# A change to a kernel

A Trainium2 kernel in Tile. Each change is traced through the code before it is run; then its result is given, and at the end why.

## The inputs

From the reference program:

~~~python
kernel_name = 'mk_pixart_seq_d1_seqx_r2_87c654'
~~~

The reference program's inputs, by name, type and shape:

~~~text
x: float32 [16, 224, 512]
cond_1024: float32 [16, 512]
ctx_1024: float32 [16, 750, 512]
L0_xcond_W_mod: float32 [512, 3072]
L0_xcond_b_mod: float32 [3072]
L0_xcond_W_qkv: float32 [512, 1536]
L0_xcond_b_qkv: float32 [1536]
L0_xcond_W_proj: float32 [512, 512]
L0_xcond_b_proj: float32 [512]
L0_xcond_W_qc: float32 [512, 512]
L0_xcond_b_qc: float32 [512]
L0_xcond_W_kvc: float32 [512, 1024]
L0_xcond_b_kvc: float32 [1024]
L0_xcond_W_cproj: float32 [512, 512]
L0_xcond_b_cproj: float32 [512]
L0_xcond_W_mlp1: float32 [512, 2048]
L0_xcond_b_mlp1: float32 [2048]
L0_xcond_W_mlp2: float32 [2048, 512]
L0_xcond_b_mlp2: float32 [512]
~~~

## The kernel

This version passes the check below. Parts that the changes do not touch are left out, as marked.

~~~python
from contextlib import ExitStack
import concourse.bass as bass
import concourse.tile as tile
from concourse import mybir
from concourse.masks import make_identity
from concourse._compat import with_exitstack
F32 = mybir.dt.float32
AF = mybir.ActivationFunctionType
ALU = mybir.AluOpType
AX = mybir.AxisListType
PSUM = bass.MemoryType.PSUM
EPS = 1e-6
# ... lines 13 to 36 left out
):
    nc = tc.nc
    B, N, H = x.shape
    S = context.shape[1]
    MLP = w_mlp1.shape[1]
    P = 128
    NH = 16
    HD = H // NH
    KC = H // P
    NF = MLP // P
    HG = P // HD
    TP = 112
    TC = N // TP
    CP = 125
    CC = S // CP
    CH = CC // 2
    PB = 2
    NP = B // PB
# ... lines 55 to 60 stand in the diff
    small = ctx.enter_context(tc.tile_pool(name="small", bufs=4))
    dram = ctx.enter_context(tc.tile_pool(name="dram", bufs=1, space=bass.MemoryType.DRAM))
    ident = const.tile([P, P], F32, name="ident")
    make_identity(nc, ident)
    eps = const.tile([P, 1], F32, name="eps")
    nc.gpsimd.memset(eps, EPS)
    neghalf = const.tile([P, 4], F32, name="neghalf")
    nc.gpsimd.memset(neghalf, -0.5)
    ones = const.tile([P, P], F32, name="ones")
    nc.gpsimd.memset(ones, 1.0)
    nms = []
    for i in range(3):
        t = const.tile([TP, TC, HG, HD], F32, name=f"nm{i}")
        nc.gpsimd.memset(t, 0.0)
        nms.append(t)
    o_mod, o_qkv = 0, 6 * KC
    o_qc = o_qkv + 3 * KC
    o_kvc = o_qc + KC
    o_mlp = o_kvc + 2 * KC
    nbias = o_mlp + NF
    brow = const.tile([nbias, P], F32, name="brow")
    for off, vec in ((o_mod, b_mod), (o_qkv, b_qkv), (o_qc, b_qc), (o_kvc, b_kvc), (o_mlp, b_mlp1)):
        rows = vec.shape[0] // P
        nc.scalar.dma_start(out=brow[off : off + rows, :], in_=vec.rearrange("(r p) -> r p", p=P))
    bcol = const.tile([P, nbias], F32, name="bcol")
    def bias_rows(pool, vec, rows, name):
        t = pool.tile([rows, vec.shape[0]], F32, name=name, bufs=1)
# ... lines 88 to 106 stand in the diff
        return tc.keep_in_program_order(nc.tensor.matmul(*args, **kw))
    def turn(*args):
        return tc.keep_in_program_order(nc.tensor.transpose(*args))
    class Norm:
        def __init__(self, outs, ins, rows):
            self.outs, self.ins, self.rows = outs, ins, rows
            self.mv = small.tile([P, 4, 2], F32, name="mv", bufs=6)
        def stats(self, i):
            r = self.rows
            st = small.tile([P, 6], F32, name="stats")
            nc.vector.bn_stats(st[:r], self.ins[i])
            nc.vector.bn_aggr(self.mv[:r, i, :], st[:r])
        def apply(self):
            r, n = self.rows, len(self.ins)
            rstd = small.tile([P, 4], F32, name="rstd")
            nb = small.tile([P, 4], F32, name="nb")
            nc.gpsimd.tensor_tensor(rstd[:r, :n], self.mv[:r, :n, 1], eps[:r].to_broadcast([r, n]), ALU.add)
            nc.gpsimd.tensor_tensor(rstd[:r, :n], rstd[:r, :n], neghalf[:r, :n], ALU.pow)
            for i in range(n):
                nc.gpsimd.tensor_scalar(
                    nb[:r, i : i + 1], self.mv[:r, i, 0:1], rstd[:r, i : i + 1], -1.0, ALU.mult, ALU.mult
                )
                nc.gpsimd.tensor_scalar(
                    self.outs[i], self.ins[i], rstd[:r, i : i + 1], nb[:r, i : i + 1], ALU.mult, ALU.add
                )
        def all(self):
# ... lines 133 to 215 stand in the diff
            ALU.mult, ALU.add,
        )
    def transpose_pair(pool, psum, xn, p, i_shift, i_scale, k):
        ps = psum.tile([P, 512], F32, name="mm")
        for t in range(PT):
            turn(ps[:, t * TP : (t + 1) * TP], xn[t // TC][:, t % TC, k * P : (k + 1) * P], ident[:TP, :TP])
        xt = pool.tile([P, PN], F32, name="xt", bufs=2 * KC)
        for j in range(PB):
            modulate(ps[:, j * N : (j + 1) * N], xt[:, j * N : (j + 1) * N], PB * p + j, k, i_shift, i_scale)
        return xt
    def max_rows(pool, psum, nm):
        ps = psum.tile([P, 512], F32, name="mm")
        for c in range(TC):
            turn(ps[:, c * TP : (c + 1) * TP], nm[:, c].rearrange("p s d -> p (s d)"), ident[:TP, :TP])
        row = pool.tile([P, N], F32, name="mrow", bufs=2)
        nc.vector.tensor_copy(row, ps[:, :N])
        return row
    def weights_t(pool, psum, row, q_ap, k_ap, chunks, rows, bufs):
        st = psum.tile([P, HG, 512], F32, name="sc")
# ... lines 235 to 242 left out
        for j, kc in enumerate(chunks):
# ... lines 244 to 248 left out
        pt = pool.tile([rows, HG, n * N], F32, name="pt", bufs=bufs)
        nc.scalar.activation(pt, st[:rows, :, : n * N], AF.Exp)
        return pt
    def values(o, pt, v_ap, chunks, rows, first, last):
        for j, kc in enumerate(chunks):
            for what in range(2):
                for s in range(HG):
                    lhs = v_ap(s, kc) if what == 0 else ones[:rows, :HD]
                    mm(
                        o[s * HD : (s + 1) * HD, what * N : (what + 1) * N], lhs,
                        pt[:, s, j * N : (j + 1) * N],
# ... lines 260 to 262 left out
    def normalize(pool, o, dst):
        rinv = pool.tile([P, N], F32, name="rinv", bufs=1)
        nc.vector.reciprocal(rinv, o[:, N : 2 * N])
        nc.vector.tensor_tensor(dst, o[:, :N], rinv, ALU.mult)
    def value_bias(pool, psum, w, vec, o_v, name):
        t = bias_rows(pool, vec, TP, name)
        ps = psum.tile([P, 512], F32, name="mm")
        for g in range(KC):
            rep = small.tile([P, TP], F32, name="rep", bufs=2)
            nc.vector.tensor_copy(rep, bcol[:, o_v + g : o_v + g + 1].to_broadcast([P, TP]))
            mm(ps[:TP, :H], rep, w[:, g, :], start=(g == 0), stop=(g == KC - 1))
        nc.vector.tensor_tensor(t, ps[:TP, :H], t, ALU.add)
        return t
# ... lines 276 to 292 stand in the diff
        xts = {}
        xns = {}
        norms = {}
        gate = {}
        def project_qk(p, m):
# ... lines 298 to 304 stand in the diff
            bm = bcol[:, o_qkv + m : o_qkv + m + 1]
            if m < KC:
                nc.vector.tensor_scalar(t, ps[:, :PN], bm, SCALE, ALU.add, ALU.mult)
            else:
                nc.scalar.activation(t, ps[:, :PN], AF.Identity, bias=bm)
            qk[p, m] = t
        def project_v(p, c):
# ... lines 312 to 318 stand in the diff
            nc.scalar.copy(t, ps[:TP, :H])
            vs[p, c] = t
        def fetch(p):
            for b in range(PB * p, PB * (p + 1)):
                xs[b] = load_x(sa, tokens(x, b), 6)
        def norm_begin(p):
            for b in range(PB * p, PB * (p + 1)):
                xns[b] = sa.tile([TP, TC, H], F32, name="xn", bufs=PB)
                norms[b] = Norm(
                    [xns[b][:, c, :] for c in range(TC)], [xs[b][:, c, :] for c in range(TC)], TP
                )
        def turn_x(p, k):
            xts.setdefault(p, []).append(
                transpose_pair(
                    sa, ps_mm, [xns[PB * p + j] for j in range(PB)], p, i_shift_a, i_scale_a, k
                )
            )
# ... lines 336 to 343 stand in the diff
        def at_slot(p, u, slot, f):
            if p < NP:
                plan.setdefault((p, u, slot), []).append(f)
# ... lines 347 to 356 stand in the diff
                    at_slot(p, 0, 0, lambda n=n: fetch(n))
                at_slot(p, 1, 0, lambda n=n: norm_begin(n))
                for t in range(PT):
                    at_slot(
                        p, 1 + t // 2, t % 2, lambda n=n, t=t: norms[PB * n + t // TC].stats(t % TC)
                    )
                for j in range(PB):
                    at_slot(p, 1 + j, 1, lambda n=n, j=j: norms[PB * n + j].apply())
                for k in range(KC):
                    at_slot(p, 4 + k // 3, 1 - k // 3, lambda n=n, k=k: turn_x(n, k))
                for t in range(PT):
                    at_slot(p, 5 + t // 2, t % 2, lambda n=n, t=t: project_v(n, t))
                at_slot(p, 7, 0, lambda n=n: project_qk(n, 0))
                at_slot(p, 7, 1, lambda n=n: project_qk(n, KC))
        def self_scores(p, g, j, nm):
            sc = ps_s.tile([P, HG, 512], F32, name="sc")
            for c in range(TC):
                for s in range(HG):
                    r = slice(s * HD, (s + 1) * HD)
                    lo = j * N + c * TP
# ... lines 377 to 380 left out
            nc.vector.tensor_reduce(
                nm[:, :, :, 0].rearrange("p c s -> p s c"),
                sc[:TP, :, : TC * N].rearrange("p s (c t) -> p s c t", c=TC),
                AX.X, ALU.max, negate=True,
            )
        def self_weights(p, g, j, row):
            return weights_t(
                sa, ps_s, row,
                lambda s: qk[p, g][s * HD : (s + 1) * HD, j * N : (j + 1) * N],
                lambda s, kc: qk[p, KC + g][
                    s * HD : (s + 1) * HD, j * N + kc * TP : j * N + (kc + 1) * TP
                ],
                range(TC), TP, 2,
            )
        def self_values(p, g, j, pt):
            o = ps_o.tile([P, 512], F32, name="o")
            values(
                o, pt, lambda s, kc: vs[p, j * TC + kc][:, (g * HG + s) * HD : (g * HG + s + 1) * HD],
                range(TC), TP, True, True,
            )
            if g == 0 and j == 0:
                at[p] = []
# ... lines 403 to 412 stand in the diff
        project_qk(0, KC)
        for t in range(PT):
            project_v(0, t)
        bproj = value_bias(sa, ps_mm, wproj, b_proj, o_qkv + 2 * KC, "bproj")
        units = [(p, g, j) for p in range(NP) for g in range(KC) for j in range(PB)]
        was = None
        for i, (p, g, j) in enumerate(units):
            u = g * PB + j
            nm = nms[i % 3]
            self_scores(p, g, j, nm)
            run(plan, (p, u, 0))
            if was:
                pt = self_weights(*was, row)
            row = max_rows(sa, ps_mm, nm)
            run(plan, (p, u, 1))
# ... lines 428 to 447 stand in the diff
        kt = {}
# ... lines 449 to 464 stand in the diff
            lo = (c % CH) * CP
# ... lines 466 to 495 stand in the diff
            xns[b] = ca.tile([TP, TC, H], F32, name="xn", bufs=1)
            norms[b] = Norm(
                [xns[b][:, c, :] for c in range(TC)], [xs[b][:, c, :] for c in range(TC)], TP
            )
        def turn_x(b, k):
            if k == 0:
                xt[b] = ca.tile([P, KC, N], F32, name="xt", bufs=2)
            ps = ps_mm.tile([P, 512], F32, name="mm")
            for i in range(2):
                for c in range(TC):
                    lo = i * N + c * TP
                    turn(ps[:, lo : lo + TP], xns[b][:, c, (k + i) * P : (k + i + 1) * P], ident[:TP, :TP])
            nc.scalar.copy(xt[b][:, k : k + 2, :], ps[:, : 2 * N].rearrange("p (k t) -> p k t", k=2))
        def project_q(b, m):
            ps = ps_mm.tile([P, 512], F32, name="mm")
            for k in range(KC):
                mm(
                    ps[:, :N], wqc[:, k, m * P : (m + 1) * P], xt[b][:, k, :],
                    start=(k == 0), stop=(k == KC - 1),
                )
# ... lines 516 to 580 stand in the diff
            def __init__(self, b, g, row):
                self.u, self.row, self.pts = (b, g), row, {}
            def weights(self, n):
                self.pts[n] = cross_weights_t(*self.u, n, self.row)
            def values(self, n):
                if n == 0:
                    self.o = ps_o.tile([P, 512], F32, name="o")
                cross_values(*self.u, n, self.o, self.pts.pop(n))
                if n == CH - 1:
                    b, g = self.u
# ... lines 591 to 616 stand in the diff
        late = None
        for i, (b, g) in enumerate(units):
            part = small.tile([TP, TC, HG, 2], F32, name="part")
            cross_max(b, g, 0, 0, part)
            run(plan, (b, g, 0))
            if late:
                late.weights(0)
# ... lines 624 to 626 left out
            if late:
                late.weights(1)
                late.values(0)
            cross_max(b, g, 1, 0, part)
            run(plan, (b, g, 3))
            if late:
                late.weights(2)
                late.values(1)
            cross_max(b, g, 1, 1, part)
# ... lines 636 to 712 stand in the diff
    "L0_xcond_W_proj", "L0_xcond_b_proj", "L0_xcond_W_qc", "L0_xcond_b_qc",
    "L0_xcond_W_kvc", "L0_xcond_b_kvc", "L0_xcond_W_cproj", "L0_xcond_b_cproj",
    "L0_xcond_W_mlp1", "L0_xcond_b_mlp1", "L0_xcond_W_mlp2", "L0_xcond_b_mlp2",
]
_OUTS = [((16, 224, 512), "float32")]
def kernel(**inputs):
# ... lines 719 to 725 left out
    for name in _INS:
        a = _np.ascontiguousarray(inputs[name])
        arrays[f"in_{name}_dram"] = a
        args.append(nc.dram_tensor(f"in_{name}_dram", a.shape, _mybir.dt.from_np(a.dtype), kind="ExternalInput").ap())
    for i, (shape, dtype) in enumerate(_OUTS):
        dt = _mybir.dt.from_np(_np.dtype(dtype))
        args.append(nc.dram_tensor(f"out_{i}_dram", shape, dt, kind="ExternalOutput").ap())
# ... lines 733 to 737 left out
~~~

## The check

Each version is built for the chip and then run in the instruction-level simulator with its race detector on. The run must end, and the outputs must be finite and agree with the reference within bounds. A version can fail by a data race, a semaphore race, a deadlock, NaN or inf, wrong values, a read of memory that it has not written, or a refusal by the build. The simulator fills memory that was never written with NaN and refuses most reads of bytes that still belong to an earlier tile. Tile gives a tile its slot at its first write; tiles of one tag take their slots in the order in which the code first writes them, while other ready work may be reordered; a deadlock over slots is found when the kernel is built.

## Change 1, to the kernel above

~~~diff
--- before.py
+++ after.py
@@ -55,6 +55,11 @@
     PT = PB * TC
     HS = CH * CP
     PN = PB * N
+    GB = 4
+    NG = B // GB
+    GT = GB * N
+    GC = GT // P
+    HT = GT // 2
     SCALE = float(HD) ** -0.5
     assert N == TC * TP and S == CC * CP and PN <= 512 and TC * N <= 512
     const = ctx.enter_context(tc.tile_pool(name="const", bufs=1))
@@ -88,19 +93,19 @@
         nc.scalar.dma_start(out=t, in_=vec.partition_broadcast(rows))
         return t
     mod_t = const.tile([P, 4 * KC, B], F32, name="mod_t")
-    gates = const.tile([B, 2, H], F32, name="gates")
     i_shift_a, i_scale_a, i_shift_m, i_scale_m = 0, KC, 2 * KC, 3 * KC
     x_self = [dram.tile([TP, TC, H], F32, name=f"x_self{b}") for b in range(B)]
-    x_cross = [dram.tile([TP, TC, H], F32, name=f"x_cross{b}") for b in range(B)]
+    x_cross = [dram.tile([GT, H], F32, name=f"x_cross{q}") for q in range(NG)]
+    gate_d = [dram.tile([B, H], F32, name=f"gate_d{i}") for i in range(2)]
     def load_x(pool, src, bufs):
         t = pool.tile([TP, TC, H], F32, name="x", bufs=bufs)
         nc.sync.dma_start(out=t, in_=src)
         return t
     def tokens(dram_x, b):
         return dram_x[b].rearrange("(c p) d -> p c d", p=TP)
-    def load_w(pool, w, name):
+    def load_w(pool, w, name, bufs=1):
         kc = w.shape[0] // P
-        t = pool.tile([P, kc, w.shape[1]], F32, name=name, bufs=1)
+        t = pool.tile([P, kc, w.shape[1]], F32, name=name, bufs=bufs)
         nc.sync.dma_start(out=t, in_=w.rearrange("(k p) n -> p k n", p=P))
         return t
     def mm(*args, **kw):
@@ -133,83 +138,85 @@
             for i in range(len(self.ins)):
                 self.stats(i)
             self.apply()
-    def gate_rows(pool, psum, which, b):
-        sel = small.tile([B, TP], F32, name="sel", bufs=2)
-        nc.vector.tensor_copy(sel, ident[:B, b : b + 1].to_broadcast([B, TP]))
-        ps = psum.tile([P, 512], F32, name="mm")
-        mm(ps[:TP, :H], sel, gates[:, which, :], start=True, stop=True)
-        g = pool.tile([TP, H], F32, name="gate", bufs=2)
-        nc.scalar.copy(g, ps[:TP, :H])
+    def gate_rows(pool, which, lo, n):
+        g = pool.tile([n, H], F32, name="gate", bufs=3)
+        at = lo
+        while at < lo + n:
+            b = at // N
+            to = min((b + 1) * N, lo + n)
+            nc.sync.dma_start(out=g[at - lo : to - lo, :], in_=gate_d[which][b].partition_broadcast(to - at))
+            at = to
         return g
     def add_to_x(pool, ps, x_ap, bias, gate):
-        t = pool.tile([TP, H], F32, name="upd", bufs=2)
+        r = ps.shape[0]
+        t = pool.tile([r, H], F32, name="upd", bufs=2)
         nc.vector.tensor_tensor(t, ps, bias, ALU.add)
         if gate is not None:
             nc.gpsimd.tensor_tensor(t, t, gate, ALU.mult)
         nc.gpsimd.tensor_tensor(x_ap, x_ap, t, ALU.add)
-    def project_heads(psum, a_t, w, lo):
-        ps = psum.tile([P, 512], F32, name="mm")
+    def project_heads(ps, a_t, w, lo):
         for g in range(KC):
             mm(ps[:TP, :H], a_t[g][:, lo : lo + TP], w[:, g, :], start=(g == 0), stop=(g == KC - 1))
         return ps[:TP, :H]
-    cross_weights = ExitStack()
     self_pools = ExitStack()
     ws = self_pools.enter_context(tc.tile_pool(name="w_self", bufs=1))
     sa = self_pools.enter_context(tc.tile_pool(name="sa", bufs=3))
+    mod_pool = ExitStack()
+    mp = mod_pool.enter_context(tc.tile_pool(name="mod", bufs=2, side="right"))
+    attention_psum = ExitStack()
+    ps_s = attention_psum.enter_context(tc.tile_pool(name="at_s", bufs=1, space=PSUM))
+    ps_mm = attention_psum.enter_context(tc.tile_pool(name="at_mm", bufs=3, space=PSUM))
+    ps_o = attention_psum.enter_context(tc.tile_pool(name="at_o", bufs=1, space=PSUM))
     xs = {}
-    with tc.tile_pool(name="mod", bufs=2, side="right") as mp, tc.tile_pool(name="mod_ps", bufs=2, space=PSUM) as mps:
-        c_in = mp.tile([B, H], F32, name="c_in", bufs=1)
-        nc.scalar.dma_start(out=c_in, in_=cond)
-        bg = mp.tile([B, 2, H], F32, name="bg", bufs=1)
-        for i in range(2):
-            lo = (2 + 3 * i) * H
-            nc.scalar.dma_start(out=bg[:, i, :], in_=b_mod[lo : lo + H].partition_broadcast(B))
-        w_part = []
-        for i in range(6):
-            wt = mp.tile([P, KC, H], F32, name="w_mod", bufs=5)
-            nc.sync.dma_start(
-                out=wt, in_=w_mod[:, i * H : (i + 1) * H].rearrange("(k p) n -> p k n", p=P)
-            )
-            w_part.append(wt)
-            if i == 2:
-                for b in range(PB):
-                    xs[b] = load_x(sa, tokens(x, b), 6)
-        c_act = mp.tile([B, H], F32, name="c_act", bufs=1)
-        nc.scalar.activation(c_act, c_in, AF.Silu)
-        ps = mps.tile([P, 512], F32, name="tr")
-        nc.tensor.transpose(ps[:, :nbias], brow, ident[:nbias, :nbias])
-        nc.vector.tensor_copy(bcol, ps[:, :nbias])
-        for i in (1, 4):
-            sl = bcol[:, o_mod + i * KC : o_mod + (i + 1) * KC]
-            nc.vector.tensor_scalar(sl, sl, 1.0, None, ALU.add)
-        c_t = mp.tile([P, KC, B], F32, name="c_t", bufs=1)
-        ps = mps.tile([P, 512], F32, name="tr")
-        for k in range(KC):
-            nc.tensor.transpose(ps[:, k * B : (k + 1) * B], c_act[:, k * P : (k + 1) * P], ident[:B, :B])
-        nc.vector.tensor_copy(c_t.rearrange("p k b -> p (k b)"), ps[:, : KC * B])
-        for i in range(6):
-            ps = mps.tile([P, 512], F32, name="mod_mm")
-            if i % 3 == 2:
+    w_part = {}
+    def load_part(i):
+        w_part[i] = load_w(mp, w_mod[:, i * H : (i + 1) * H], "w_mod", 2)
+    c_in = mp.tile([B, H], F32, name="c_in", bufs=1)
+    nc.scalar.dma_start(out=c_in, in_=cond)
+    load_part(0)
+    for b in range(PB):
+        xs[b] = load_x(sa, tokens(x, b), 6)
+    load_part(1)
+    wq, wk, wv = (load_w(ws, w_qkv[:, i * H : (i + 1) * H], f"wqkv{i}") for i in range(3))
+    bg = mp.tile([B, 2, H], F32, name="bg", bufs=1)
+    for i in range(2):
+        lo = (2 + 3 * i) * H
+        nc.scalar.dma_start(out=bg[:, i, :], in_=b_mod[lo : lo + H].partition_broadcast(B))
+    c_act = mp.tile([B, H], F32, name="c_act", bufs=1)
+    nc.scalar.activation(c_act, c_in, AF.Silu)
+    c_t = mp.tile([P, KC, B], F32, name="c_t", bufs=1)
+    ps = ps_mm.tile([P, 512], F32, name="mm")
+    for k in range(KC):
+        turn(ps[:, k * B : (k + 1) * B], c_act[:, k * P : (k + 1) * P], ident[:B, :B])
+    nc.vector.tensor_copy(c_t.rearrange("p k b -> p (k b)"), ps[:, : KC * B])
+    ps = ps_mm.tile([P, 512], F32, name="mm")
+    turn(ps[:, :nbias], brow, ident[:nbias, :nbias])
+    nc.vector.tensor_copy(bcol, ps[:, :nbias])
+    for i in (1, 4):
+        sl = bcol[:, o_mod + i * KC : o_mod + (i + 1) * KC]
+        nc.vector.tensor_scalar(sl, sl, 1.0, None, ALU.add)
+    def make_part(i):
+        w = w_part[i]
+        ps = ps_mm.tile([P, 512], F32, name="mm")
+        if i % 3 == 2:
+            for k in range(KC):
+                mm(ps[:B, :H], c_t[:, k, :], w[:, k, :], start=(k == 0), stop=(k == KC - 1))
+            g = mp.tile([B, H], F32, name="gates", bufs=1)
+            nc.vector.tensor_tensor(g, ps[:B, :H], bg[:, i // 3, :], ALU.add)
+            nc.sync.dma_start(out=gate_d[i // 3], in_=g)
+        else:
+            slot = (i // 3) * 2 + i % 3
+            for m in range(KC):
                 for k in range(KC):
-                    nc.tensor.matmul(
-                        ps[:B, :H], c_t[:, k, :], w_part[i][:, k, :], start=(k == 0), stop=(k == KC - 1)
+                    mm(
+                        ps[:, m * B : (m + 1) * B], w[:, k, m * P : (m + 1) * P], c_t[:, k, :],
+                        start=(k == 0), stop=(k == KC - 1),
                     )
-                nc.vector.tensor_tensor(gates[:, i // 3, :], ps[:B, :H], bg[:, i // 3, :], ALU.add)
-            else:
-                slot = (i // 3) * 2 + i % 3
-                for m in range(KC):
-                    for k in range(KC):
-                        nc.tensor.matmul(
-                            ps[:, m * B : (m + 1) * B],
-                            w_part[i][:, k, m * P : (m + 1) * P],
-                            c_t[:, k, :],
-                            start=(k == 0), stop=(k == KC - 1),
-                        )
-                for m in range(KC):
-                    nc.vector.tensor_scalar(
-                        mod_t[:, slot * KC + m, :], ps[:, m * B : (m + 1) * B],
-                        bcol[:, o_mod + i * KC + m : o_mod + i * KC + m + 1], None, ALU.add,
-                    )
+            for m in range(KC):
+                nc.vector.tensor_scalar(
+                    mod_t[:, slot * KC + m, :], ps[:, m * B : (m + 1) * B],
+                    bcol[:, o_mod + i * KC + m : o_mod + i * KC + m + 1], None, ALU.add,
+                )
     def modulate(psum_ap, dst, b, k, i_shift, i_scale):
         nc.vector.tensor_scalar(
             dst, psum_ap, mod_t[:, i_scale + k, b : b + 1], mod_t[:, i_shift + k, b : b + 1],
@@ -276,17 +283,28 @@
     def run(plan, key):
         for f in plan.pop(key, ()):
             f()
-    with (
-        tc.tile_pool(name="sa_s", bufs=1, space=PSUM) as ps_s,
-        tc.tile_pool(name="sa_mm", bufs=3, space=PSUM) as ps_mm,
-        tc.tile_pool(name="sa_o", bufs=1, space=PSUM) as ps_o,
-    ):
-        wc_pool = cross_weights.enter_context(tc.tile_pool(name="w_cross", bufs=1, side="right"))
-        wqkv = load_w(ws, w_qkv, "wqkv")
-        wproj = load_w(ws, w_proj, "wproj")
-        wqc = load_w(wc_pool, w_qc, "wqc")
-        wkvc = load_w(wc_pool, w_kvc, "wkvc")
-        wcproj = load_w(wc_pool, w_cproj, "wcproj")
+    cx = {}
+    cnorms = {}
+    def load_ctx(b, hf):
+        for c in range(hf * CH, (hf + 1) * CH):
+            t = cw["cx"].tile([CP, H], F32, name="cx")
+            nc.sync.dma_start(out=t, in_=context[b, c * CP : (c + 1) * CP, :])
+            cx[b, c] = t
+        ts = [cx[b, c] for c in range(hf * CH, (hf + 1) * CH)]
+        cnorms[b, hf] = Norm(ts, ts, CP)
+    cross_weights = ExitStack()
+    context_pools = ExitStack()
+    cw = {}
+    def load_cross():
+        mod_pool.close()
+        p = cross_weights.enter_context(tc.tile_pool(name="w_cross", bufs=1, side="right"))
+        cw["qc"] = load_w(p, w_qc, "wqc")
+        cw["proj"] = load_w(p, w_cproj, "wcproj")
+        cw["mx"] = cross_weights.enter_context(tc.tile_pool(name="mx", bufs=4, side="right"))
+        p = context_pools.enter_context(tc.tile_pool(name="w_kv", bufs=1, side="right"))
+        cw["k"], cw["v"] = (load_w(p, w_kvc[:, i * H : (i + 1) * H], f"wkvc{i}") for i in range(2))
+        cw["cx"] = context_pools.enter_context(tc.tile_pool(name="cx", bufs=2 * CH, side="right"))
+    if True:
         qk = {}
         vs = {}
         at = {}
@@ -298,7 +316,7 @@
             ps = ps_mm.tile([P, 512], F32, name="mm")
             for k in range(KC):
                 mm(
-                    ps[:, :PN], wqkv[:, k, m * P : (m + 1) * P], xts[p][k],
+                    ps[:, :PN], (wq, wk)[m // KC][:, k, (m % KC) * P : (m % KC + 1) * P], xts[p][k],
                     start=(k == 0), stop=(k == KC - 1),
                 )
             t = sa.tile([P, PN], F32, name="qk", bufs=6)
@@ -312,7 +330,7 @@
             ps = ps_mm.tile([P, 512], F32, name="mm")
             for k in range(KC):
                 mm(
-                    ps[:TP, :H], xts[p][k][:, c * TP : (c + 1) * TP], wqkv[:, k, 2 * H : 3 * H],
+                    ps[:TP, :H], xts[p][k][:, c * TP : (c + 1) * TP], wv[:, k, :],
                     start=(k == 0), stop=(k == KC - 1),
                 )
             t = sa.tile([TP, H], F32, name="v", bufs=2 * PT)
@@ -336,8 +354,8 @@
         def project(p, t):
             b, c = PB * p + t // TC, t % TC
             if c == 0:
-                gate[b] = gate_rows(sa, ps_mm, 0, b)
-            add_to_x(sa, project_heads(ps_mm, at[p], wproj, t * TP), xs[b][:, c, :], bproj, gate[b])
+                gate[b] = gate_rows(sa, 0, b * N, TP)
+            add_to_x(sa, project_heads(ps_mm.tile([P, 512], F32, name="mm"), at[p], wproj, t * TP), xs[b][:, c, :], bproj, gate[b])
             if c == TC - 1:
                 nc.sync.dma_start(out=x_self[b], in_=xs[b])
         plan = {}
@@ -347,10 +365,21 @@
         for p in range(NP):
             for g in range(1, KC):
                 at_slot(p, 2 * g - 2, 0, lambda p=p, g=g: project_qk(p, g))
-                at_slot(p, 2 * g - 2, 1, lambda p=p, g=g: project_qk(p, KC + g))
+                at_slot(
+                    p, 2 * g - 2 + (p == NP - 1), 1 - (p == NP - 1), lambda p=p, g=g: project_qk(p, KC + g)
+                )
             if p:
                 for t in range(PT):
-                    at_slot(p, 1 + t // 2 * 2, t % 2, lambda p=p, t=t: project(p - 1, t))
+                    u, slot = (1 + t // 2 * 2, t % 2) if p < NP - 1 else ((3, 1), (5, 1), (6, 0), (7, 0))[t]
+                    at_slot(p, u, slot, lambda p=p, t=t: project(p - 1, t))
+            else:
+                at_slot(p, 1, 0, lambda: make_part(2))
+                at_slot(p, 1, 1, lambda: make_part(3))
+                at_slot(p, 1, 1, lambda: load_part(4))
+                at_slot(p, 1, 1, lambda: load_part(5))
+                at_slot(p, 3, 0, lambda: make_part(4))
+                at_slot(p, 3, 1, lambda: make_part(5))
+                at_slot(p, 3, 1, load_cross)
             n = p + 1
             if n < NP:
                 if n > 1:
@@ -403,10 +432,15 @@
             if j == 0:
                 at[p].append(sa.tile([P, PN], F32, name="at", bufs=KC + 2))
             normalize(sa, o, at[p][g][:, j * N : (j + 1) * N])
-        fetch(1)
         norm_begin(0)
         for j in range(PB):
             norms[j].all()
+        make_part(0)
+        make_part(1)
+        load_part(2)
+        load_part(3)
+        fetch(1)
+        wproj = load_w(ws, w_proj, "wproj")
         for k in range(KC):
             turn_x(0, k)
         project_qk(0, 0)
@@ -428,20 +462,59 @@
             if was:
                 self_values(*was, pt)
             was = (p, g, j)
+            if i == len(units) - 4:
+                for hf in range(2):
+                    load_ctx(0, hf)
+                    cnorms[0, hf].all()
         self_values(*was, self_weights(*was, row))
         for t in range(PT):
             project(NP - 1, t)
         assert not plan
     self_pools.close()
-    with (
-        tc.tile_pool(name="ca", bufs=2) as ca,
-        tc.tile_pool(name="ca_s", bufs=1, space=PSUM) as ps_s,
-        tc.tile_pool(name="ca_mm", bufs=3, space=PSUM) as ps_mm,
-        tc.tile_pool(name="ca_o", bufs=1, space=PSUM) as ps_o,
-    ):
+    mlp_in = ExitStack()
+    mlp = {}
+    mx = {}
+    def mlp_begin():
+        context_pools.close()
+        p = mlp_in.enter_context(tc.tile_pool(name="ml_in", bufs=1, side="right", reuse_waits="tile"))
+        mlp["in"] = p
+        mlp["w1"] = [load_w(p, w_mlp1[:, i * H : (i + 1) * H], f"w1_{i}") for i in range(MLP // H)]
+    def mlp_load(i):
+        q, c = divmod(i, GC)
+        mx[i] = cw["mx"].tile([P, H], F32, name="mx")
+        nc.sync.dma_start(out=mx[i], in_=x_cross[q][c * P : (c + 1) * P, :])
+    def mlp_norm(i):
+        Norm([mx[i]], [mx[i]], P).all()
+    def mlp_turn(psum, i):
+        q, c = divmod(i, GC)
+        if c == 0:
+            mlp["xt"] = [mlp["in"].tile([P, GT], F32, name=f"mxt{k}") for k in range(KC)]
+        xn = mx.pop(i)
+        ps = psum.tile([P, 512], F32, name="mm")
+        for k in range(KC):
+            turn(ps[:, k * P : (k + 1) * P], xn[:, k * P : (k + 1) * P], ident)
+        lo, hi = c * P, (c + 1) * P
+        while lo < hi:
+            b = lo // N
+            to = min((b + 1) * N, hi)
+            for k in range(KC):
+                at = (k - c) * P
+                modulate(
+                    ps[:, at + lo : at + to], mlp["xt"][k][:, lo:to], q * GB + b, k, i_shift_m, i_scale_m
+                )
+            lo = to
+    def mlp_1(ps, m, half):
+        w, lo = mlp["w1"][m // KC], (m % KC) * P
+        for k in range(KC):
+            mm(
+                ps[:, :HT], w[:, k, lo : lo + P], mlp["xt"][k][:, half * HT : (half + 1) * HT],
+                start=(k == 0), stop=(k == KC - 1),
+            )
+    wqc, wcproj, wkc, wvc = cw["qc"], cw["proj"], cw["k"], cw["v"]
+    cxt_pool = context_pools.enter_context(tc.tile_pool(name="cxt", bufs=4, side="right", reuse_waits="tile"))
+    with tc.tile_pool(name="ca", bufs=2, reuse_waits="tile") as ca:
         xs = {}
         xns = {}
-        cx = {}
         cxt = {}
         xt = {}
         qt = {}
@@ -449,16 +522,9 @@
         vt = {}
         at = {}
         norms = {}
-        def load_ctx(b, hf):
-            for c in range(hf * CH, (hf + 1) * CH):
-                t = ca.tile([CP, H], F32, name="cx", bufs=2 * CH)
-                nc.sync.dma_start(out=t, in_=context[b, c * CP : (c + 1) * CP, :])
-                cx[b, c] = t
-            ts = [cx[b, c] for c in range(hf * CH, (hf + 1) * CH)]
-            norms[b, hf] = Norm(ts, ts, CP)
         def turn_ctx(b, c):
             if c % CH == 0:
-                cxt[b, c // CH] = ca.tile([P, KC, HS], F32, name="cxt", bufs=2)
+                cxt[b, c // CH] = cxt_pool.tile([P, KC, HS], F32, name="cxt")
             ps = ps_mm.tile([P, 512], F32, name="mm")
             for k in range(KC):
                 turn(ps[:, k * CP : (k + 1) * CP], cx[b, c][:, k * P : (k + 1) * P], ident[:CP, :CP])
@@ -466,30 +532,29 @@
             nc.scalar.copy(
                 cxt[b, c // CH][:, :, lo : lo + CP], ps[:, : KC * CP].rearrange("p (k t) -> p k t", k=KC)
             )
-        def project_k(b, hf, m):
-            if hf == 0 and m == 0:
-                kt[b] = ca.tile([P, KC, S], F32, name="kt", bufs=2)
+        def project_k(b, m, hf):
+            if hf == 0:
+                kt[b, m] = ca.tile([P, S], F32, name="kt", bufs=3)
             ps = ps_mm.tile([P, 512], F32, name="mm")
             for k in range(KC):
                 mm(
-                    ps[:, :HS], wkvc[:, k, m * P : (m + 1) * P], cxt[b, hf][:, k, :],
+                    ps[:, :HS], wkc[:, k, m * P : (m + 1) * P], cxt[b, hf][:, k, :],
                     start=(k == 0), stop=(k == KC - 1),
                 )
             nc.scalar.activation(
-                kt[b][:, m, hf * HS : (hf + 1) * HS], ps[:, :HS], AF.Identity,
+                kt[b, m][:, hf * HS : (hf + 1) * HS], ps[:, :HS], AF.Identity,
                 bias=bcol[:, o_kvc + m : o_kvc + m + 1],
             )
         def project_v(b, c):
-            if c == 0:
-                vt[b] = ca.tile([CP, CC, H], F32, name="vt", bufs=2)
+            vt[b, c] = ca.tile([CP, H], F32, name="vt", bufs=2 * CC)
             ps = ps_mm.tile([P, 512], F32, name="mm")
             lo = (c % CH) * CP
             for k in range(KC):
                 mm(
-                    ps[:CP, :H], cxt[b, c // CH][:, k, lo : lo + CP], wkvc[:, k, H : 2 * H],
+                    ps[:CP, :H], cxt[b, c // CH][:, k, lo : lo + CP], wvc[:, k, :],
                     start=(k == 0), stop=(k == KC - 1),
                 )
-            nc.scalar.copy(vt[b][:, c, :], ps[:CP, :H])
+            nc.scalar.copy(vt[b, c], ps[:CP, :H])
         def fetch(b):
             xs[b] = load_x(ca, x_self[b], 4)
         def norm_begin(b):
@@ -516,65 +581,81 @@
             t = ca.tile([P, N], F32, name="qt", bufs=3)
             nc.vector.tensor_scalar(t, ps[:, :N], bcol[:, o_qc + m : o_qc + m + 1], SCALE, ALU.add, ALU.mult)
             qt[b, m] = t
-        def project(b, c):
-            add_to_x(ca, project_heads(ps_mm, at[b], wcproj, c * TP), xs[b][:, c, :], bcproj, None)
+        def project(b, c, ps=None):
+            if ps is None:
+                ps = ps_mm.tile([P, 512], F32, name="mm")
+            add_to_x(ca, project_heads(ps, at[b], wcproj, c * TP), xs[b][:, c, :], bcproj, None)
             if c == TC - 1:
-                nc.sync.dma_start(out=x_cross[b], in_=xs[b])
+                lo = b % GB * N
+                nc.sync.dma_start(
+                    out=x_cross[b // GB][lo : lo + N, :].rearrange("(c p) d -> p c d", p=TP), in_=xs[b]
+                )
         plan = {}
         def at_slot(b, g, slot, f):
             plan.setdefault((b, g, slot), []).append(f)
         for b in range(B):
-            for g in range(1, KC):
-                at_slot(b, g - 1, (0, 4, 4)[g - 1], lambda b=b, g=g: project_q(b, g))
+            n = b + 1
+            for g in range(KC):
+                f, m = (b, g + 1) if g < KC - 1 else (n, 0)
+                if f < B:
+                    for hf in range(2):
+                        at_slot(b, g, 2 * hf, lambda f=f, m=m, hf=hf: project_k(f, m, hf))
+                    at_slot(b, g, 4, lambda f=f, m=m: project_q(f, m))
             if b:
                 at_slot(b, 1, 3, lambda b=b: project(b - 1, 0))
-                at_slot(b, 2, 0, lambda b=b: project(b - 1, 1))
-            n = b + 1
+                at_slot(b, 2, 4, lambda b=b: project(b - 1, 1))
+            else:
+                for c in range(CC):
+                    at_slot(0, 0, c // 2 + 1, lambda c=c: project_v(0, c))
             if n < B:
                 for c in range(CH):
-                    at_slot(b, 0, 0, lambda n=n, c=c: turn_ctx(n, c))
-                    at_slot(b, 1, 2, lambda n=n, c=c: turn_ctx(n, CH + c))
-                for m in range(KC):
-                    at_slot(b, 0, 1 + m, lambda n=n, m=m: project_k(n, 0, m))
-                    at_slot(b, 2 + m // 3, (1 + m) % 4 if m < 3 else 0, lambda n=n, m=m: project_k(n, 1, m))
-                for c in range(CH):
-                    at_slot(b, 1, c, lambda n=n, c=c: project_v(n, c))
-                    at_slot(b, 3, 1 + c, lambda n=n, c=c: project_v(n, CH + c))
-                at_slot(b, 1, 0, lambda n=n: fetch(n))
+                    at_slot(b, 0, 1, lambda n=n, c=c: turn_ctx(n, c))
+                    at_slot(b, 1, 4, lambda n=n, c=c: turn_ctx(n, CH + c))
+                for c, (u, slot) in enumerate(((0, 3), (1, 1), (2, 1), (2, 3), (3, 1), (3, 3))):
+                    at_slot(b, u, slot, lambda n=n, c=c: project_v(n, c))
+                at_slot(b, 0, 4, lambda n=n: fetch(n))
                 at_slot(b, 1, 3, lambda n=n: norm_begin(n))
                 at_slot(b, 1, 3, lambda n=n: norms[n].stats(0))
                 at_slot(b, 1, 4, lambda n=n: norms[n].stats(1))
                 at_slot(b, 1, 4, lambda n=n: norms[n].apply())
                 for k in range(0, KC, 2):
-                    at_slot(b, 3, 2, lambda n=n, k=k: turn_x(n, k))
-                at_slot(b, 3, 4, lambda n=n: project_q(n, 0))
+                    at_slot(b, 3, k, lambda n=n, k=k: turn_x(n, k))
+            if n == B:
+                for c in range(4):
+                    at_slot(b, 1, c, lambda c=c: mlp_load(c))
+                    at_slot(b, 2, c, lambda c=c: mlp_norm(c))
+                at_slot(b, 2, 4, mlp_begin)
+                for c in range(GC - 1):
+                    slot = (0, 0, 1, 2, 3, 4)[c]
+                    at_slot(b, 3, slot, lambda c=c: mlp_turn(ps_mm, c))
+                    if 4 + c < GC:
+                        at_slot(b, 3, slot, lambda c=c: mlp_load(4 + c))
+                        at_slot(b, 3, slot + 1, lambda c=c: mlp_norm(4 + c))
             if b + 2 < B:
-                at_slot(b, 0, 1, lambda b=b: load_ctx(b + 2, 0))
-                at_slot(b, 1, 3, lambda b=b: load_ctx(b + 2, 1))
-                for c in range(CH):
-                    at_slot(b, 2, c, lambda b=b, c=c: norms[b + 2, 0].stats(c))
-                    at_slot(b, 3, c, lambda b=b, c=c: norms[b + 2, 1].stats(c))
-                at_slot(b, 2, 3, lambda b=b: norms[b + 2, 0].apply())
-                at_slot(b, 3, 3, lambda b=b: norms[b + 2, 1].apply())
+                for hf in range(2):
+                    at_slot(b, (0, 1)[hf], (2, 4)[hf], lambda b=b, hf=hf: load_ctx(b + 2, hf))
+                    for c in range(CH):
+                        at_slot(b, 2 + hf, c, lambda b=b, hf=hf, c=c: cnorms[b + 2, hf].stats(c))
+                    at_slot(b, 2 + hf, 3, lambda b=b, hf=hf: cnorms[b + 2, hf].apply())
         def cross_max(b, g, c, hf, part):
             sc = ps_s.tile([P, HG, 512], F32, name="sc")
             for s in range(HG):
                 r = slice(s * HD, (s + 1) * HD)
                 mm(
                     sc[:TP, s, :HS], qt[b, g][r, c * TP : (c + 1) * TP],
-                    kt[b][r, g, hf * HS : (hf + 1) * HS], start=True, stop=True,
+                    kt[b, g][r, hf * HS : (hf + 1) * HS], start=True, stop=True,
                 )
             nc.vector.tensor_reduce(part[:, c, :, hf], sc[:TP, :, :HS], AX.X, ALU.max, negate=True)
         def cross_weights_t(b, g, n, row):
             return weights_t(
                 ca, ps_s, row,
                 lambda s: qt[b, g][s * HD : (s + 1) * HD, :],
-                lambda s, kc: kt[b][s * HD : (s + 1) * HD, g, kc * CP : (kc + 1) * CP],
+                lambda s, kc: kt[b, g][s * HD : (s + 1) * HD, kc * CP : (kc + 1) * CP],
                 (2 * n, 2 * n + 1), CP, 3,
             )
         def cross_values(b, g, n, o, pt):
             values(
-                o, pt, lambda s, kc: vt[b][:, kc, (g * HG + s) * HD : (g * HG + s + 1) * HD],
+                o, pt, lambda s, kc: vt[b, kc][:, (g * HG + s) * HD : (g * HG + s + 1) * HD],
                 (2 * n, 2 * n + 1), CP, n == 0, n == CH - 1,
             )
         class Late:
@@ -591,26 +672,18 @@
                     t = ca.tile([P, N], F32, name="at", bufs=KC + 2)
                     normalize(ca, self.o, t)
                     at.setdefault(b, []).append(t)
-        load_ctx(0, 0)
-        load_ctx(0, 1)
         fetch(0)
         norm_begin(0)
+        norms[0].all()
         for hf in range(2):
-            norms[0, hf].all()
-            if hf == 0:
-                norms[0].all()
             for c in range(hf * CH, (hf + 1) * CH):
                 turn_ctx(0, c)
-            if B > 1:
-                load_ctx(1, hf)
-            for m in range(KC):
-                project_k(0, hf, m)
-            for c in range(hf * CH, (hf + 1) * CH):
-                project_v(0, c)
+            load_ctx(1, hf)
+            project_k(0, 0, hf)
         for k in range(0, KC, 2):
             turn_x(0, k)
         for hf in range(2):
-            norms[1, hf].all()
+            cnorms[1, hf].all()
         project_q(0, 0)
         bcproj = value_bias(ca, ps_mm, wcproj, b_cproj, o_kvc + KC, "bcproj")
         units = [(b, g) for b in range(B) for g in range(KC)]
@@ -636,77 +709,82 @@
             nm = nms[i % 3]
             nc.vector.tensor_reduce(nm[:, :, :, 0], part, AX.X, ALU.min)
             run(plan, (b, g, 4))
-            row = max_rows(ca, ps_mm, nm)
             if late:
                 late.values(2)
-            late = Late(b, g, row)
+            late = Late(b, g, max_rows(ca, ps_mm, nm))
+        early = {}
         for n in range(CH):
             late.weights(n)
+            if n == 0:
+                mlp_turn(ps_mm, GC - 1)
+            early[n, 0] = ps_mm.tile([P, 512], F32, name="mm")
+            mlp_1(early[n, 0], n, 0)
             late.values(n)
+        sc = ps_s.tile([P, HG, 512], F32, name="sc")
+        for m in range(2):
+            early[m, 1] = sc[:, TC + m, :]
+            mlp_1(early[m, 1], m, 1)
         for c in range(TC):
-            project(B - 1, c)
+            project(B - 1, c, sc[:, c, :])
         assert not plan
-    cross_weights.close()
-    with (
-        tc.tile_pool(name="w_mlp", bufs=1) as wm,
-        tc.tile_pool(name="ml", bufs=2) as ml,
-        tc.tile_pool(name="ml_h", bufs=3, space=PSUM) as ps_h,
-        tc.tile_pool(name="ml_mm", bufs=4, space=PSUM) as ps_mm,
-    ):
-        w1 = []
-        for i in range(MLP // H):
-            t = wm.tile([P, KC, H], F32, name=f"w1_{i}")
-            nc.sync.dma_start(
-                out=t, in_=w_mlp1[:, i * H : (i + 1) * H].rearrange("(k p) n -> p k n", p=P)
-            )
-            w1.append(t)
-        w2 = []
-        for i in range(MLP // H):
-            t = wm.tile([P, KC, H], F32, name=f"w2_{i}")
-            nc.sync.dma_start(
-                out=t, in_=w_mlp2[i * H : (i + 1) * H, :].rearrange("(k p) n -> p k n", p=P)
-            )
-            w2.append(t)
-        bmlp2 = bias_rows(ml, b_mlp2, TP, "bmlp2")
-        xs = {}
-        def mlp_in(p):
-            xns = []
-            for b in range(PB * p, PB * (p + 1)):
-                xs[b] = load_x(ml, x_cross[b], 2 * PB)
-                xn = ml.tile([TP, TC, H], F32, name="xn", bufs=PB)
-                Norm([xn[:, c, :] for c in range(TC)], [xs[b][:, c, :] for c in range(TC)], TP).all()
-                xns.append(xn)
-            return [transpose_pair(ml, ps_mm, xns, p, i_shift_m, i_scale_m, k) for k in range(KC)]
-        xt = mlp_in(0)
-        for p in range(NP):
-            hs = []
-            for m in range(NF):
-                ps = ps_h.tile([P, PN], F32, name="h_ps")
-                w, lo = w1[m // KC], (m % KC) * P
-                for k in range(KC):
-                    mm(
-                        ps, w[:, k, lo : lo + P], xt[k], start=(k == 0), stop=(k == KC - 1)
-                    )
-                t = ml.tile([P, PN], F32, name="h", bufs=NF + 4)
-                nc.scalar.activation(
-                    t, ps, AF.Gelu_apprx_tanh, bias=bcol[:, o_mlp + m : o_mlp + m + 1]
-                )
-                hs.append(t)
-            if p + 1 < NP:
-                xt = mlp_in(p + 1)
-            for j in range(PB):
-                b = PB * p + j
-                gate = gate_rows(ml, ps_mm, 1, b)
-                for c in range(TC):
+    with tc.tile_pool(name="ml", bufs=3, reuse_waits="tile") as ml:
+        hs = {}
+        def gelu(ps, m, half):
+            if half == 0:
+                hs[m] = ml.tile([P, GT], F32, name="h", bufs=NF + 1)
+            nc.scalar.activation(
+                hs[m][:, half * HT : (half + 1) * HT], ps[:, :HT], AF.Gelu_apprx_tanh,
+                bias=bcol[:, o_mlp + m : o_mlp + m + 1],
+            )
+        for (m, half), ps in early.items():
+            gelu(ps, m, half)
+        attention_psum.close()
+        w2 = [load_w(ml, w_mlp2[i * H : (i + 1) * H, :], f"w2_{i}") for i in range(MLP // H)]
+        bmlp2 = bias_rows(ml, b_mlp2, P, "bmlp2")
+        resid = {}
+        def fetch(i):
+            if i < NG * GC:
+                q, c = divmod(i, GC)
+                t = ml.tile([P, H], F32, name="xr")
+                nc.sync.dma_start(out=t, in_=x_cross[q][c * P : (c + 1) * P, :])
+                resid[i] = t, gate_rows(ml, 1, i * P, P)
+        fetch(0)
+        fetch(1)
+        with (
+            tc.tile_pool(name="ml_h", bufs=4, space=PSUM, reuse_waits="tile") as ps_h,
+            tc.tile_pool(name="ml_mm", bufs=4, space=PSUM, reuse_waits="tile") as ps_mm,
+        ):
+            for q in range(NG):
+                for m in range(NF):
+                    for half in range(2):
+                        if q or (m, half) not in early:
+                            ps = ps_h.tile([P, 512], F32, name="h_ps")
+                            mlp_1(ps, m, half)
+                            gelu(ps, m, half)
+                more = q + 1 < NG
+                if more:
+                    mlp_load((q + 1) * GC)
+                    mlp_load((q + 1) * GC + 1)
+                for c in range(GC):
+                    i = q * GC + c
+                    if more:
+                        if c + 2 < GC:
+                            mlp_load(i + GC + 2)
+                        mlp_norm(i + GC)
                     ps = ps_mm.tile([P, 512], F32, name="mm")
-                    lo = j * N + c * TP
                     for m in range(NF):
                         mm(
-                            ps[:TP, :H], hs[m][:, lo : lo + TP], w2[m // KC][:, m % KC, :],
+                            ps[:, :H], hs[m][:, c * P : (c + 1) * P], w2[m // KC][:, m % KC, :],
                             start=(m == 0), stop=(m == NF - 1),
                         )
-                    add_to_x(ml, ps[:TP, :H], xs[b][:, c, :], bmlp2, gate)
-                nc.sync.dma_start(out=out[b].rearrange("(c p) d -> p c d", p=TP), in_=xs[b])
+                    fetch(i + 2)
+                    if more:
+                        mlp_turn(ps_mm, i + GC)
+                    x_r, gate = resid.pop(i)
+                    add_to_x(ml, ps[:, :H], x_r, bmlp2, gate)
+                    nc.sync.dma_start(out=out.flatten_outer_dims()[i * P : (i + 1) * P, :], in_=x_r)
+    mlp_in.close()
+    cross_weights.close()
 _INS = [
     "x", "cond_1024", "ctx_1024",
     "L0_xcond_W_mod", "L0_xcond_b_mod", "L0_xcond_W_qkv", "L0_xcond_b_qkv",
~~~

### Trace

**Step 1: hunks in diff order.**
- Constants: GB=4, NG=4, GT=896, GC=7, HT=448 (B=16, N=224, H=512, KC=4, TP=112, TC=2, PB=2, NP=8, PT=4, PN=448; six `project_v` slots give CC=6, CH=3, HS=375).
- Buffers: `gates` leaves const; DRAM `gate_d[2]` and `x_cross[q]` [896, 512] appear; `load_w` takes bufs.
- `gate_rows` becomes a DMA broadcast; `add_to_x` sizes `upd` from ps; `project_heads` takes ps.
- Modulation: pool `mod` on the right, `w_mod` bufs=2, `load_part`/`make_part`; PSUM pools at_s (4 banks), at_mm (3), at_o (1).
- Cross weights: `load_cross` closes `mod` and opens w_cross, mx(4), w_kv, cx(6).
- Self phase: wq/wk/wv split, parts placed in `plan`, and new slots for `project` and `project_qk` when p = NP-1.
- Context load is moved into the self tail; `mlp_*` helpers and a `cxt` pool (4) appear.
- Cross phase: per-m `kt` (3), per-chunk `vt` (12), new plan, early MLP work in mm and sc.
- MLP: groups of 896 tokens, `h` bufs 17, `xr`/`gate` 3, PSUM 4+4.

**Step 2: modulation ring.** `w_mod` has two slots. The order is load 0, load 1, make 0, make 1, load 2, load 3; then make 2 at (0,1,0); make 3, load 4, load 5 at (0,1,1); make 4 at (0,3,0); make 5 then `load_cross` at (0,3,1). Every load follows the last use of its slot. `mod_t` slots 0 and 1 are written before `turn_x(0,k)`. Slots 2 and 3 are written before `mlp_turn`. Each m group in the bank ends before the next `start`, so cleared bits cost nothing.

**Step 3: gates.** `make_part(2)` stores `gate_d[0]` during p=0, and the first read is `project(0,0)` in p=1. `make_part(5)` precedes the MLP reads. For chunk i=1, rows 128 to 255 split at 224 into 96 and 32 rows, which fits [128, 512].

**Step 4: self-phase SBUF in bytes.** w_self is 4·8192 = 32768. sa: x 24576, xn 8192, xt 14336, qk 10752, v 16384, gate 6144, upd 4096, mrow 1792, pt 14336, at 10752, rinv 896, bproj 2048 = 114304. Right side: 16384+8192+16384+12288 = 53248. Const is about 5952 and small about 1728. The total is 208000 against about 212,800 (224 KiB less 16 KiB scratch). It fits by the printed tiles; the left-out lines of `weights_t` might add some.

**Step 5: does the `at` ring in the self phase hold with the new last-pair slots?** The ring is `sa.tile([P, PN], F32, name="at", bufs=KC + 2)`, six slots. One `at[p][g]` is first written by `normalize` in `self_values(p, g, 0, pt)`. The unit loop calls `self_values(*was, pt)` at the end of the following unit, after `run(plan, (p, u, 1))`. So `at[p][g]` is written at the end of u = 2g+1.

Each `project(p-1, t)` reads all four tiles, through `for g in range(KC): mm(..., a_t[g][:, lo : lo + TP], ...)`.

Middle pair, p=3: the projections of pair 2 sit at (1,0), (1,1), (3,0), (3,1). `at[3][0]` at the end of u=1 is the fifth live tile. `at[3][1]` at the end of u=3 is the sixth. `at[3][2]` at the end of u=5 follows `project(2,3)`, so it finds a free slot.

Last pair, p=7: `((3, 1), (5, 1), (6, 0), (7, 0))[t]` puts `project(6,3)` at (7,7,0). `at[6]` keeps four slots until then. `at[7][0]` (u=1) and `at[7][1]` (u=3) take the other two. `at[7][2]`, written at the end of u=5, is the seventh tile and must wait for `at[6][0]`, whose last reader is `project(6,3)` in u=7.

**Step 6: can the schedule simply run `project(6,3)` earlier?** Matmuls go through `tc.keep_in_program_order(nc.tensor.matmul(...))`, so TensorE keeps code order. Between the end of u=5 and (7,7,0) stands `self_values(7, 2, 1, pt)` at the end of u=6. It takes `ps_o.tile([P, 512], F32, name="o")` from a pool with `bufs=1`. That slot still belongs to the o of (7,2,0), which is released only after `nc.vector.tensor_tensor(dst, o[:, :N], rinv, ALU.mult)`, whose dst is `at[7][2]`.

The cycle is: `normalize` of (7,2,0) waits for an `at` slot; the slot waits for `project(6,3)`; `project(6,3)` stands behind the value matmuls of (7,2,1) on TensorE; those wait for the o bank; the bank waits for `normalize` of (7,2,0). No choice of ready work breaks it, and no printed line enlarges the ring.

**Step 7: other self slots at p=7.** `project_qk(7, KC+g)` moves to (7, 2g-1, 0). Its first reader is `self_scores` for (7,g,0) at u=2g, one unit later, so the name exists in time.

**Step 8: cross rings.** `kt` has three slots. `project_k(b,g+1,0)` in unit g coexists with kt[g] and the late kt[g-1], which makes three; kt[g-1] ends with `late.weights(2)` of that unit. For `vt`, `project_v(n,0)` at (b,0,3) reuses vt[b-1,0], whose last read is `late.values(0)`, coded before `run(plan, (b, g, 3))`. Six cx tiles are turned at (b,0,1) and (b,1,4) before the loads into them. The last use of `wkc` is (15,2,2), before `mlp_begin` at (15,2,4). The lines holding `run` for slots 1 and 2 are left out.

**Step 9: early MLP and tail.** `mlp_turn(ps_mm, 6)` frees its bank before the three `early[n,0]` tiles fill at_mm. sc indices 2 and 3 hold `early[m,1]`, while indices 0 and 1 serve `project(15,c)`: separate banks. All early gelus are emitted before `attention_psum.close()`. mx holds at most four tiles, and `xr` holds i, i+1 and i+2 in three slots. In `mlp_turn`, `at + lo` equals k·128 at the chunk start, so the token columns agree.

**Step 10: weighing.** The one fault found is the seventh live `at` tile in pair 7, against six slots, closed into a cycle by the single o bank and TensorE's fixed order. It depends on no timing and should be found while slots are assigned at build. The narrow SBUF total still fits, and no race or wrong index was found. The forecast is a deadlock.

Verdict before the run: it deadlocks (chance of passing: 4 in 100).

### Result

The version deadlocked.

~~~text
DeadlockException: Deadlock detected!
Tile rep_5298 (needed by I-5299, InstTensorCopy from kernel.py::279) is waiting for a slot of tag 'rep' (without tag= or offset=, a tile's tag is its name) of pool 'small' (bufs=2); all of that tag's slots are held by rep_5292, rep_5295.
Tile cx_5185 (needed by I-5186, InstDMACopy from kernel.py::291) is waiting for a slot of tag 'cx' (without tag= or offset=, a tile's tag is its name) of pool 'cx' (bufs=6); all of that tag's slots are held by cx_4821, cx_4823, cx_4825, cx_4847, cx_4849, cx_4851.
Tile at_4937 (needed by I-4940, InstTensorTensor from kernel.py::273) is waiting for a slot of tag 'at' (without tag= or offset=, a tile's tag is its name) of pool 'sa' (bufs=6); all of that tag's slots are held by at_4079, at_4229, at_4390, at_4519, at_4634, at_4760.
Tile o_4982 (needed by I-4983, InstMatmult from kernel.py::112) is waiting for a slot of tag 'o' (without tag= or offset=, a tile's tag is its name) of pool 'at_o' (bufs=1); all of that tag's slots are held by o_4920.
If the tiles on a line above must be live at the same time, raise bufs= for their tag or give some of them another tag.
  line 811, in kernel: with _tile.TileContext(nc) as tc:
~~~

## Trying a fix

Steps 5 and 6 found it: `at_4937`, needed by I-4940, is the seventh tile against `bufs=6`, and `o_4982` waits behind `o_4920`. The `cx` and `rep` lines belong to later code. A seventh slot keeps the change's projection slots; moving `project(6, 3)` would not.

~~~diff
--- before.py
+++ after.py
@@ -431,5 +431,5 @@
                 at[p] = []
             if j == 0:
-                at[p].append(sa.tile([P, PN], F32, name="at", bufs=KC + 2))
+                at[p].append(sa.tile([P, PN], F32, name="at", bufs=KC + 3))
             normalize(sa, o, at[p][g][:, j * N : (j + 1) * N])
         norm_begin(0)
~~~

Seven slots hold four tiles of pair 6 and three of pair 7. The eighth, at[7][3], is written at the end of u=7, after project(6, 3) at (7, 7, 0). The ring grows by 1792 bytes, so the total of step 4 becomes 209792 against about 212,800. Left-out tiles could still overflow it, or a later fault may have been hidden, but the cross and MLP rings recount cleanly. Chance of passing: 88 in 100.

The patched version passed the check.

The run confirms that a seventh `at` slot ends the deadlock and that the larger ring still fits; the patched version was not run on a chip. The patch cures the fault and keeps every slot of the change, giving up 1792 bytes. In code order, moving both `project(6, 2)` and `project(6, 3)` to (7, 5, 1) would also free a slot in time, but no run tested that.

## Why change 1 failed

The deciding rule combines the slot rule of the check with the code's own order: a full ring deadlocks when the last reader that would free a slot stands behind work that itself waits for the next write to that ring. Here `mm` keeps `project(6, 3)` behind the value matmuls of (7, 2, 1), and these wait for the one `o` slot, which `normalize` frees only by writing `at[7][2]`. Before the change every pair used `1 + t // 2 * 2`, so `project(6, 3)` ran in u=3, before `at[7][2]` was written; that protected the same six slots.

On a chip. The build stops while the instructions are being ordered, so no program exists and nothing reaches a chip.

The trace in hindsight. Steps 5 and 6 decided it, and the message bears them out.

One side remark in step 5 is false: "`at[3][1]` at the end of u=3 is the sixth" live tile. `project(2, 3)` sits at (3, 1), which `run` executes before that unit's `self_values`. In code order `at[2]` has then had its last reader, and only `at[3][0]` and `at[3][1]` are still needed. The finding for pair 7 does not rest on it.

Step 4's doubt about the narrow space sum is settled by the patched version, which builds with a larger ring. Step 4 admits left-out lines of `weights_t`, step 8 those that run slots 1 and 2; the check of the patched version raised no objection to either.

To carry over. When a change delays the readers of a ring of tiles in a software-pipelined plan, recount, for each stage whose readers moved, how many tiles are held at each new write, and check whether the delayed reader stands behind work on an ordered engine that needs that write.
